# A change to a kernel

A Trainium2 kernel in raw Bass. Each change is traced through the code before it is run; then its result is given, and at the end why.

## The inputs

From the reference program:

~~~python
kernel_name = 'mk_perceiver_d2_seqx_r4_d91a01'
~~~

The reference program's inputs, by name, type and shape:

~~~text
x: float32 [2, 64, 256]
ctx_2048: float32 [2, 1024, 512]
L0_xattn_Wq: float32 [256, 1024]
L0_xattn_Wkv: float32 [512, 2048]
L0_xattn_null_kv: float32 [2, 64]
L0_xattn_Wout: float32 [1024, 256]
L0_xattn_ln_scale: float32 [256]
L0_xattn_ln_bias: float32 [256]
L0_attn_Wq: float32 [256, 256]
L0_attn_Wk: float32 [256, 256]
L0_attn_Wv: float32 [256, 256]
L0_attn_Wo: float32 [256, 256]
L0_attn_bo: float32 [256]
L0_attn_ln_g: float32 [256]
L0_attn_ln_b: float32 [256]
L0_attn_q_gamma: float32 [64]
L0_attn_k_gamma: float32 [64]
L0_ffn_gate_w1: float32 [256, 256]
L0_ffn_gate_b1: float32 [256]
L0_ffn_gate_w2: float32 [8, 256]
L0_ffn_gate_b2: float32 [8]
L0_ffn_W1: float32 [1024, 256]
L0_ffn_b1: float32 [1024]
L0_ffn_W2: float32 [256, 1024]
L0_ffn_b2: float32 [256]
L0_ffn_TW1: float32 [8, 1024, 256]
L0_ffn_Tb1: float32 [8, 1024]
L0_ffn_TW2: float32 [8, 256, 1024]
L0_ffn_Tb2: float32 [8, 256]
L1_xattn_w_qkv: float32 [768, 256]
L1_xattn_w_proj: float32 [256, 256]
L1_xattn_b_proj: float32 [256]
L1_attn_norm_w: float32 [256]
L1_attn_in_w: float32 [1288, 256]
L1_attn_conv_w: float32 [768, 4]
L1_attn_conv_b: float32 [768]
L1_attn_dt_bias: float32 [8]
L1_attn_A_log: float32 [8]
L1_attn_D_param: float32 [8]
L1_attn_gnorm_w: float32 [512]
L1_attn_out_w: float32 [256, 512]
L1_attn_scorer_w1: float32 [64, 256]
L1_attn_scorer_w2: float32 [1, 64]
L1_attn_summ_w: float32 [64, 256]
L1_attn_q_w: float32 [64, 256]
L1_attn_k_w: float32 [64, 64]
L1_attn_v_w: float32 [256, 64]
L1_attn_gate_w: float32 [256, 512]
L1_ffn_W1: float32 [8, 256, 1024]
L1_ffn_b1: float32 [8, 1024]
L1_ffn_W2: float32 [8, 1024, 256]
L1_ffn_b2: float32 [8, 256]
L1_ffn_Wr: float32 [256, 8]
L1_ffn_br: float32 [8]
~~~

## The kernel

This version passes the check below. Parts that the changes do not touch are left out, as marked.

~~~python
from contextlib import ExitStack
import concourse.bass as bass
import numpy as np
from concourse import mybir
ALU = mybir.AluOpType
ACT = mybir.ActivationFunctionType
F32 = mybir.dt.float32
F32R = mybir.dt.float32r
AX_X = mybir.AxisListType.X
P = 128
B, NQ, DIM = 2, 64, 256
TOK = B * NQ
NCTX, CTX = 1024, 512
KT = DIM // P
# ... lines 15 to 17 left out
INNER = H0 * DH0
PAIRS = H0 // 2
HA = 4
F, E = 1024, 8
FT = F // P
H1, DH1 = 16, 16
DIN, DST, NH, HD = 512, 128, 8, 64
CONV, TAPS = DIN + 2 * DST, 4
CHT = CONV // P
PAD = NQ + TAPS - 1
POOL, SD, RETDIM = 50, 64, 16
QUARTERS = [(hf, k) for hf in range(2) for k in range(KT)]
XM = [(part, hf, k) for hf in range(2) for part in range(2) for k in range(KT)]
XM_BANK = (1, 7, 2, 3, 6, 0, 1, 7)
XM_AT = [[XM.index((part, hf, k)) for hf, k in QUARTERS] for part in range(2)]
GIVEN_MOE = 7
UNIT = 2048
TERMS = ((0, 0), (0, 1), (1, 0))
UNITS = (["wq", "wk0", "wk1", "wv0", "wv1", "wout", "att", "f1b"] + [f"f1e{e}" for e in range(E)]
         + ["f2b"] + [f"f2e{e}" for e in range(E)] + ["xat", "mb1", "mb2", "mb3"]
         + [f"m1e{e}" for e in range(E)] + [f"m2e{e}" for e in range(E)])
SPLIT = [u for u in UNITS if u[:3] in ("f1e", "f2b", "f2e", "m1e", "m2e")]
RELEASE = {u: n + 1 for n, u in enumerate([u for u in UNITS if u not in SPLIT])}
HALF, SLOTS = UNIT // 2, 4
MOE0 = 2 * SPLIT.index("m1e0")
def half_of(u, n):
    return 2 * SPLIT.index(u) + n
def _made_by(maker_of, p):
    maker = maker_of(p)
    return maker, 1 + sum(1 for q in range(p) if maker_of(q) == maker)
def hi_maker(p):
    return "gpsimd" if MOE0 <= p < MOE0 + SLOTS else "scalar"
LO_SPLIT = 704
def lo_parts(p):
    if hi_maker(p) == "gpsimd":
        return {"gpsimd": (0, HALF)}
    if p < SLOTS:
        return {"vector": (0, HALF)}
    return {"vector": (0, LO_SPLIT), "gpsimd": (LO_SPLIT, HALF)}
def slot_free(p):
    if p < SLOTS:
        return "units_used", RELEASE["wout" if p < 2 else "att"]
    return half_used(p - SLOTS)
def hi_done(p):
    maker, n = _made_by(hi_maker, p)
    return "hi_by_" + maker, n
def lo_done(p):
    return [("lo_by_" + maker, sum(1 for q in range(p + 1) if maker in lo_parts(q))) for maker in lo_parts(p)]
def half_used(p):
    u = SPLIT[p // 2]
    if u[1] == "2" and p % 2:
        e = -1 if u == "f2b" else int(u[3:])
        return "y_ps", e + 2 if u[0] == "f" else E + 2 + e + 1
# ... lines 71 to 77 stand in the diff
def _lay(table, items):
    at = 0
    for name, n in items:
        table[name] = (at, at + n)
        at += n
    return at
NCONST = _lay(CONST, [("ident", P), ("neghalf", 1), ("ones", P), ("same", P), ("causal", P), ("tie", P), ("neg", P),
                      ("hmask", 8), ("dec", E), ("fold", NQ), ("headof", 2), ("sum4", 2 * 32),
                      ("ownhead", 32)])
NCOLS = _lay(COLS, [("gate_b1", KT), ("conv_w", CHT * TAPS), ("conv_b", CHT), ("nk", 1), ("gw2", KT * E),
                    ("wr", KT * E), ("D", DIN // P), ("gnorm_w", DIN // P)])
NVECS = _lay(VECS, [("ln_scale", DIM), ("ln_bias", DIM), ("ln_g", DIM), ("ln_b", DIM), ("bo", DIM),
                    ("qk_gamma", 2 * DH0), ("gate_b2", E), ("nv", DH0), ("b_proj", DIM), ("norm_w", DIM),
                    ("dt_bias", NH), ("A_log", NH), ("sw2", SD), ("br", E)])
BIAS1, BIAS2 = (0, F), (F, F + DIM)
NROWS = F + DIM
N_RSQRT, RSQRT_K, RSQRT_Q, RSQRT_PAIR = 10, 3, 4, 7
ROWT = B * PAIRS
GROUPS = ROWT // 2
CHUNKS, CHUNK = 16, 1024
TURN = PAIRS
SPLIT_BEHIND = {0: (4, 5), 1: (6,), 2: (7,), TURN + 1: (12, 13), TURN + 2: (14, 15)}
SPLIT_IN_OP = (8, 9, 10, 11)
STAGE = (0, 1, 2, 3, 0, 1, 4, 0, 1, 4, 0, 5, 1, 4, 0, 5)
QK_SET = (2, 1, 3, 2, 3, 2, 3, 3)
QK_AFTER = {j: 1 + max(i for i in range(j) if QK_SET[i] == QK_SET[j]) for j in range(3, PAIRS)}
LATE_KEYS = {r: r - 4 for r in range(4, 4 + PAIRS)}
def plan_places():
    last, plan = {}, []
    def put(unit, place, after=None):
        need = []
        before = last.get(place)
        if before in SPLIT:
            need += lo_done(half_of(before, 1))
        count = max(RELEASE.get(before, 0), RELEASE.get(after, 0))
        if count:
            need.append(("units_used", count))
        last[place] = unit
        plan.append((unit, place, need))
    for unit, place in zip(UNITS[:7], (0, 1, 2, 3, 2, 0, 1)):
        put(unit, place)
        if unit in ("wout", "att"):
            plan[-1][2].append(("ql_sb", PAIRS + (PAIRS // 2 if unit == "wout" else PAIRS)))
    cycle = list(range(NR, NR + NA + NB))
    units = UNITS[UNITS.index("f1b"):]
    freed = units.index("xat") + 1 + len(cycle)
    for n, unit in enumerate(units[:freed]):
        place = cycle[n % len(cycle)]
        put(unit, place, after="wout" if n < len(cycle) else None)
    for n in range(NC):
        put(units[freed + n], NR + NA + NB + n, after="xat")
    for n, unit in enumerate(units[freed + NC:]):
        put(unit, cycle[(freed + n) % len(cycle)])
# ... lines 131 to 147 left out
ONCE = {
    "tensor_made": [
        "null_ps", "out0_ps", "kA_ps", "qA_ps", "vA_ps", "qTA_ps", "kTA_ps", "simA_ps", "ptA_ps", "outA_ps", "gh_ps", "g_ps",
        "q1_ps", "k1_ps", "v1_ps", "rb_ps", "o1T_ps", "out1_ps", "xbc_ps", "dt_ps", "z_ps", "decay_ps", "G_ps",
        "xs_ps", "ym_ps", "y_tok_ps", "ssq_ps", "sc_ps", "pq_ps", "km_ps", "vm_ps", "lg_ps",
        "scT_ps", "rank_ps", "pmT_ps", "retT_ps", "ret_ps", "gate_ps", "route_ps", "maskT_ps"],
    "scalar_made": [
        "sqk_ready", "qr_sb", "sqq_ready", "qTA_sb", "kTA_sb", "simA_exp", "ptA_sb", "gT_sb", "xat_dup", "k1_sb", "rb_sb", "expA", "xbc_sbA", "dte",
# ... lines 156 to 162 left out
def perceiver_kernel(nc, x_in, ctx_in, ctxT_in, units_in, const_in, cols_in, vecs_in, rows_in, gate_in, out):
    with ExitStack() as stack:
# ... lines 165 to 167 left out
        def ev(name):
            if name not in names:
                names[name] = stack.enter_context(nc.semaphore(name))
            return names[name]
        ticked = {kind: [] for kind in ONCE}
        def made(name):
            kind = next(k for k, results in ONCE.items() if name in results)
            return ev(kind), ONCE[kind].index(name) + 1
        def tick(name):
            kind = next(k for k, results in ONCE.items() if name in results)
            ticked[kind].append(name)
            assert ticked[kind] == ONCE[kind][:len(ticked[kind])], "ONCE is not in the program's order"
            return ev(kind), 1
        with ExitStack() as pairs:
# ... lines 182 to 185 left out
            QP = pair("q_keys", CT, PAIRS, P)
# ... lines 187 to 199 left out
        work = sb("work", PAIRS * TOK)
# ... lines 201 to 207 left out
        xT = sb("xT", KT, TOK)
        vsb = sb("vsb", DIM)
# ... lines 210 to 227 left out
        def bank(n):
            return W[n // 2][:, 512 * (n % 2):512 * (n % 2) + 512]
# ... lines 230 to 235 left out
        null_s = cut(small, 48, B * PAIRS)
        negm = cut(small, 64, B * PAIRS)
# ... lines 238 to 243 left out
        selfmax = cut(small, 176, B * PAIRS)
        z1 = cut(small, 192, B * PAIRS, 2)
        z1s, rinv1 = cut(small, 224, B * PAIRS), cut(small, 240, B * PAIRS)
# ... lines 247 to 256 left out
        oT0 = cut(top, 2048, PAIRS, TOK)
# ... lines 258 to 261 left out
        QF = cut(work, 0, PAIRS, TOK)
        NVL = cut(vsb, 0, 2, DH0)
# ... lines 264 to 267 left out
        SA, PTA, SQ = cut(scr, 1536, HA, NQ), cut(scr, 1792, HA // 2, TOK), cut(scr, 2304, 2, DIM)
# ... lines 269 to 281 left out
        WDUP = cut(scr, 2048, KT, 2, 4, P)
        PT1 = [cut(scr, 2048 + 1152 * n, 9, TOK) for n in range(2)]
        SELF, K1 = cut(scr, 4352, B, PAIRS, NQ), cut(scr, 5376, 4, TOK)
# ... lines 285 to 306 left out
        def q_raw(j):
            at = PLACE["wq" if j < PAIRS // 2 else "wk0"] * UNIT + (j % (PAIRS // 2)) * CT * P
# ... lines 309 to 327 left out
        def _(sync):
# ... lines 329 to 350 left out
            for n in range(3, len(PLAN)):
                load(n)
                if PLAN[n][0] == "f2e0":
                    for b in range(B):
                        for jp, kh in ROWS_OF:
                            at = 64 * jp + 32 * kh
                            src = ctxT_in[b, 0:DIM, kh * 512:(kh + 1) * 512].rearrange("(m j p) k -> j p m k", j=2, p=32)
                            sync.dma_start(KEYS[at:at + 32, b], src[jp]).then_inc(ev("ctxT_in"), 16)
# ... lines 359 to 367 left out
        def _(pool):
            def load_chunk(n):
# ... lines 370 to 372 left out
                if STAGE[n] == 5 and not before:
                    pool.wait_ge(ev("qp_ps"), PAIRS)
# ... lines 375 to 417 left out
        def _(act):
            turned = [0]
            def keep_xT(ps):
                turned[0] += 1
                act.wait_ge(ev("xT_ps"), turned[0])
                act.copy(xT[:, :, :], ps[:, 0:DIM].rearrange("p (k t) -> p k t", k=KT)).then_inc(ev("xT_sb"), 1)
            def keep_w_hi(u, halves=(0, 1)):
                for p in [half_of(u, n) for n in halves]:
                    act.wait_ge(ev(f"place{PLACE[u]}"), LANDED[u])
                    act.wait_ge(ev(slot_free(p)[0]), slot_free(p)[1])
                    act.copy(w_slot(0, p), half_in(p)).then_inc(ev(hi_done(p)[0]), 1)
            def hidden(n, func):
# ... lines 430 to 436 left out
                for hf in range(2):
                    act.wait_ge(ev("uT_ps"), 2 * n + hf + 1)
                    act.copy(UTS[0][:, 4 * hf:4 * hf + 4, :], bank(6 + hf).rearrange("p (t m) -> p t m", t=4))\
                        .then_inc(ev("uh_sb"), 1)
            def keep_hi(n):
# ... lines 442 to 446 left out
                act.copy(chunk_of(n, 0), stage_of(n)).then_inc(ev("ctx_hi"), 1)
# ... lines 448 to 451 left out
            def keep_q(j):
                act.wait_ge(ev("qp_ps"), j + 1)
                act.copy(q_raw(j), q_keys(j, 1)).then_inc(ev("q_raw"), 1)
                act.copy(q_split(0, j), q_keys(j, 0)).then_inc(ev("qh_sb"), 1)
            def keep_first_q():
                act.wait_ge(ev("qp_ps"), 1)
                act.copy(q_split(0, 0), q_keys(0, 0)).then_inc(ev("qh_sb"), 1)
# ... lines 459 to 461 left out
                act.copy(q_raw(0), q_keys(0, 1)).then_inc(ev("q_raw"), 1)
            def keep_q_hi(j):
                act.wait_ge(ev("sim_done"), j + 1)
                act.wait_ge(ev("q_raw"), j + 1)
                act.copy(q_split(0, j), q_raw(j)).then_inc(ev("qh_sb"), 1)
            def keep_probs_hi(r):
                for c in range(2):
                    act.wait_ge(ev("pt_ps"), 2 * r + c + 1)
                    act.copy(PT[0][:, 4 * c:4 * c + 4, (r % 2) * P:(r % 2 + 1) * P],
                             bank(4 + c).rearrange("p (t m) -> p t m", t=4)).then_inc(ev("ph_sb"), 1)
            def keep_op(g):
                for c in range(CT):
# ... lines 474 to 478 left out
                    act.copy(op[g % 2][:, c], bank67("op_sb", CT * g + c)[:, 0:2 * P].rearrange("p (h q) -> p h q", h=4))\
# ... lines 480 to 506 left out
                for n in SPLIT_BEHIND.get(r, ()):
                    keep_hi(n)
                if r in LATE_KEYS:
                    keep_q_hi(LATE_KEYS[r])
            keep_op(GROUPS - 1)
            keep_xT(bank(1))
            act.wait_ge(*made("kA_ps"))
            act.activation(SQ[:, 0], bank(2)[:, 0:DIM], ACT.Square).then_inc(*tick("sqk_ready"))
            act.wait_ge(*made("qA_ps"))
            act.copy(QR, bank(3)[:, 0:DIM]).then_inc(*tick("qr_sb"))
            act.activation(SQ[:, 1], bank(3)[:, 0:DIM], ACT.Square).then_inc(*tick("sqq_ready"))
            act.wait_ge(*made("vA_ps"))
            act.copy(vsb[:, :], bank(6)[:, 0:DIM])
            act.copy(VSW, bank(7)[:, 0:DIM]).then_inc(ev("v_sb"), 1)
            act.wait_ge(*made("qTA_ps"))
            act.copy(QKT[:, 0:2], bank(4)[:, 0:DIM].rearrange("p (t m) -> p t m", t=2)).then_inc(*tick("qTA_sb"))
            act.wait_ge(*made("kTA_ps"))
            act.copy(QKT[:, 2:4], bank(5)[:, 0:DIM].rearrange("p (t m) -> p t m", t=2)).then_inc(*tick("kTA_sb"))
            act.wait_ge(*made("simA_max"))
            act.activation(SA, SA, ACT.Exp, scale=DH0 ** -0.5).then_inc(*tick("simA_exp"))
            keep_w_hi("f1e0", [0])
            act.wait_ge(*made("ptA_ps"))
            act.copy(PTA, bank(5)[:, 0:DIM].rearrange("p (t m) -> p t m", t=2)).then_inc(*tick("ptA_sb"))
            keep_xT(bank(0))
            keep_w_hi("f1e0", [1])
            keep_xT(bank(0))
            keep_w_hi("f1e1", [0])
            act.wait_ge(*made("gh_ps"))
            act.wait_ge(ev("cols_in"), 16)
            for o in range(KT):
                act.activation(HG[:, o, :], bank(1)[:, o * P:(o + 1) * P], ACT.Relu, bias=p_("gate_b1")[:, o:o + 1])\
                    .then_inc(ev("hg_ready"), 1)
            keep_w_hi("f1e1", [1])
            act.wait_ge(ev("gmix_ready"), 1)
            for e in range(E):
                for b in range(B):
                    act.mul(XS[0][:, e, :, b * NQ:(b + 1) * NQ], xT[:, :, b * NQ:(b + 1) * NQ], gmix[:, b, e:e + 1])\
                        .then_inc(ev("xh_ready"), 1)
                if e >= 2:
                    keep_w_hi(f"f1e{e}")
                if e == 2:
                    act.wait_ge(ev("gT_ps"), 1)
                    act.copy(GT[0:E + 1, :], bank(3)[0:E + 1, 0:TOK]).then_inc(*tick("gT_sb"))
            keep_w_hi("f2b")
            hidden(0, ACT.Gelu_apprx_tanh)
            for e in range(E):
                keep_w_hi(f"f2e{e}")
            act.wait_ge(ev(f"place{PLACE['xat']}"), LANDED["xat"])
            for k in range(KT):
                w = unit("xat")[:, k * 768:k * 768 + 512].rearrange("p (j d) -> p j d", d=32)
                ins = act.copy(WDUP[:, k].rearrange("p n m (j u d) -> p (n m j) u d", j=2, u=2), bc(w, 2, 2))
            ins.then_inc(*tick("xat_dup"))
            act.activation(z1[:, 0, 0:1], c_("neghalf"), ACT.Exp)
# ... lines 560 to 567 stand in the diff
                    q = r - 2
                    for n, (t, bk) in enumerate(((0, 4), (6, 7))):
                        act.wait_ge(ev("pt1_ps"), 3 * q + (1, 3)[n])
                        if q >= 2:
                            act.wait_ge(ev("pv1_ps"), q - 1)
                        act.copy(PT1[q % 2][:, t:t + 3, :], bank(bk)[:, 0:3 * P].rearrange("p (t m) -> p t m", t=3))\
                            .then_inc(ev("pt1_sbA"), 1)
                if r < ROWT:
                    b, j = r % 2, r // 2
                    m = b * PAIRS + j
                    act.wait_ge(ev("negm1_ready"), r + 1)
                    if r >= 4:
# ... lines 580 to 587 stand in the diff
            keep_xT(bank(0))
            act.wait_ge(*made("xbc_ps"))
            act.copy(XP[:, 4:6, :, TAPS - 1:], bank(3)[:, 0:2 * TOK].rearrange("p (t b q) -> p t b q", t=2, b=B))\
                .then_inc(*tick("xbc_sbA"))
            act.wait_ge(*made("xbc_sbA"))
            act.wait_ge(*made("xbc_sbV"))
            act.wait_ge(*made("dtn_ready"))
            act.activation(dte, dtn, ACT.Exp).then_inc(*tick("dte"))
            for t in range(CHT):
                act.activation(C1[:, t, :].rearrange("p (b q) -> p b q", b=B), XP[:, t, :, TAPS - 1:], ACT.Identity,
                               bias=p_("conv_b")[:, t:t + 1], scale=cw[:, t, TAPS - 1:TAPS]).then_inc(ev("tap3"), 1)
            act.wait_ge(*made("dte"))
            act.activation(dte, dte, ACT.Ln, bias=1.0).then_inc(*tick("dtl"))
            act.wait_ge(*made("z_ps"))
            act.activation(ZT, bank(4), ACT.Tanh, scale=0.5).then_inc(*tick("z_tanh"))
            act.wait_ge(*made("conv_done"))
            act.activation(TH, C1.rearrange("p t m -> p (t m)"), ACT.Tanh, scale=0.5).then_inc(*tick("conv_tanh"))
            act.wait_ge(*made("decay_ps"))
            act.copy(cums, bank(5)[:, 0:NH]).then_inc(*tick("cums"))
            act.wait_ge(*made("cums"))
            for h in range(NH):
                ex = act.activation(EX[:, h, :], W[1][:, h * TOK:(h + 1) * TOK], ACT.Exp, bias=cums[:, h:h + 1])
            ex.then_inc(*tick("ex_ready"))
            act.wait_ge(*made("G_ps"))
            act.mul(GM, bank(6)[:, 0:TOK], 0.25).then_inc(*tick("gm_ready"))
            act.wait_ge(*made("ya_ready"))
            act.activation(YSQ, YA, ACT.Square).then_inc(*tick("ysq_ready"))
            keep_xT(bank(0))
            act.wait_ge(*made("pq_ps"))
            act.copy(PQ[0:SD], bank(2)[0:SD, 0:2 * TOK].rearrange("p (n t) -> p n t", n=2)).then_inc(*tick("pq_sb"))
            act.wait_ge(*made("scz"))
            act.activation(sct, scz, ACT.Tanh, scale=0.5).then_inc(*tick("sct"))
            act.wait_ge(*made("km_ps"))
            act.copy(KM[0:SD, :], bank(3)[0:SD, 0:TOK]).then_inc(*tick("km_sb"))
            act.wait_ge(*made("vm_ps"))
            act.copy(VM, bank(4)[:, 0:DIM]).then_inc(*tick("vm_sb"))
            act.wait_ge(*made("lmax"))
            act.activation(PM, LG, ACT.Exp, bias=lmax, accum_out=zsum).then_inc(*tick("pm_exp"))
            act.wait_ge(*made("pmT_ps"))
            act.copy(PMT, bank(0)[:, 0:P]).then_inc(*tick("pmT_sb"))
            act.wait_ge(*made("retT_ps"))
            act.copy(RETT, bank(3)[:, 0:DIM].rearrange("p (k t) -> p k t", k=KT)).then_inc(*tick("retT_sb"))
            act.wait_ge(*made("gate_ps"))
            act.activation(GTH, bank(6)[:, 0:DIM], ACT.Tanh, scale=0.5).then_inc(*tick("gate_tanh"))
            keep_xT(bank(0))
            act.wait_ge(ev("xn_ready"), GIVEN_MOE)
            act.copy(HNS[0], hn[:, :]).then_inc(*tick("hn_hi"))
            act.wait_ge(*made("rneg"))
            act.activation(rl, rl, ACT.Exp, bias=rneg, accum_out=rz).then_inc(*tick("rz"))
            act.wait_ge(*made("maskT_ps"))
            act.copy(MASKT[0:E, :], bank(0)[0:E, 0:TOK]).then_inc(*tick("maskT_sb"))
            for n, (hf, k) in enumerate(QUARTERS):
                act.wait_ge(ev("xm_ps"), XM_AT[0][n] + 1)
                act.copy(XS[0][:, 4 * hf:4 * hf + 4, k, :], bank(XM_BANK[XM_AT[0][n]]).rearrange("p (e t) -> p e t", e=4))\
# ... lines 642 to 649 left out
        def _(dve):
            steps, asked, given = [0], [0], [0]
            def step(ins):
                steps[0] += 1
                ins.then_inc(ev("vector_step"), 1)
                dve.wait_ge(ev("vector_step"), steps[0])
            def rsqrt(ins, meanwhile=None):
                asked[0] += 1
                ins.then_inc(ev("var_ready"), 1)
# ... lines 659 to 670 left out
            def give(ins):
                given[0] += 1
                ins.then_inc(ev("xn_ready"), 1)
# ... lines 674 to 696 left out
            def keep_q_lo(b, j):
                dve.wait_ge(ev("qh_sb"), b * PAIRS + j + 1)
# ... lines 699 to 711 left out
            def softmax0(r):
                dve.wait_ge(ev("sim_done"), r + 1)
                step(dve.tensor_reduce(mx[:, r % 2:r % 2 + 1], W[r % 2][:, :], AX_X, ALU.max))
# ... lines 715 to 782 left out
            step(dve.tensor_reduce(ssq[:, 0:HA], SQ[:, 0].rearrange("p (h d) -> p h d", h=HA), AX_X, ALU.add))
# ... lines 784 to 789 left out
            step(dve.tensor_reduce(ssq[:, HA:], SQ[:, 1].rearrange("p (h d) -> p h d", h=HA), AX_X, ALU.add))
            rsqrt(dve.tensor_scalar(ssq[:, HA:], ssq[:, HA:], 1.0 / DH0, 1e-16, ALU.mult, ALU.max))
            dve.wait_ge(*made("simA_ps"))
            for m in range(2):
                ins = dve.tensor_reduce(smax[:, 2 * m:2 * m + 2], bank(m)[:, 0:2 * NQ].rearrange("p (i q) -> p i q", i=2),
                                        AX_X, ALU.max)
            step(ins)
            for h in range(HA):
                i, m = h // 2, h % 2
                ins = dve.tensor_scalar(SA[:, h], bank(m)[:, i * NQ:(i + 1) * NQ], smax[:, 2 * m + i:2 * m + i + 1],
                                        rqk[:, HA + h:HA + h + 1], ALU.subtract, ALU.mult)
            ins.then_inc(*tick("simA_max"))
            dve.wait_ge(*made("simA_exp"))
            step(dve.tensor_reduce(ssum, SA, AX_X, ALU.add))
# ... lines 804 to 811 left out
            dve.wait_ge(ev("hg_ready"), 2)
            step(dve.tensor_reduce(hmean, HG.rearrange("p k (b s) -> p k b s", b=B), AX_X, ALU.add))
            dve.wait_ge(ev("cols_in"), 16)
            dve.tensor_tensor(HM.rearrange("p k (b e) -> p k b e", b=B),
                              bc(p_("gw2").rearrange("p (k e) -> p k e", k=KT), 2, B), bc(hmean, 3, E), ALU.mult)\
                .then_inc(*tick("hm_ready"))
            keep_w_lo("f1e1", [1])
            dve.wait_ge(*made("g_ps"))
            dve.scalar_tensor_tensor(out=gmix, in0=bank(2)[:, 0:B * E].rearrange("p (b e) -> p b e", b=B),
                                     scalar=1.0 / NQ, in1=bc(v_("gate_b2"), 1, B), op0=ALU.mult, op1=ALU.add)\
                .then_inc(ev("gmix_ready"), 1)
            dve.wait_ge(ev("gmix_ready"), 1)
            for e in range(E):
                for b in range(B):
                    dve.wait_ge(ev("xh_ready"), B * e + b + 1)
                    dve.scalar_tensor_tensor(out=XS[1][:, e, :, b * NQ:(b + 1) * NQ], in0=xT[:, :, b * NQ:(b + 1) * NQ],
                                             scalar=gmix[:, b, e:e + 1], in1=f32(XS[0][:, e, :, b * NQ:(b + 1) * NQ]),
                                             op0=ALU.mult, op1=ALU.subtract).then_inc(ev("xl_ready"), 1)
                if e == 0:
                    dve.tensor_copy(gtok[0:NQ, 0:E], gmix[0:NQ, 0, :]).then_inc(ev("gtok_ready"), 1)
                    dve.tensor_copy(gtok[NQ:P, 0:E], gmix[NQ:P, 1, :]).then_inc(ev("gtok_ready"), 1)
                    dve.tensor_copy(gtok[:, E:E + 1], c_("ones")[:, 0:1]).then_inc(ev("gtok_ready"), 1)
                if e >= 2:
                    keep_w_lo(f"f1e{e}")
            keep_w_lo("f2b")
            use_hidden(0)
            for n in range(E + 1):
                if n < E:
                    keep_w_lo(f"f2e{n}")
                dve.wait_ge(ev("y_ps"), n + 1)
                if n == 0:
                    dve.tensor_tensor(x[:, :], bank(0)[:, 0:DIM], x[:, :], ALU.add).then_inc(ev("y_used"), 1)
                else:
                    dve.scalar_tensor_tensor(out=x[:, :], in0=bank(n % 4)[:, 0:DIM], scalar=gtok[:, n - 1:n],
                                             in1=x[:, :], op0=ALU.mult, op1=ALU.add).then_inc(ev("y_used"), 1)
                dve.wait_ge(ev("y_used"), n + 1)
            give(norm(x[:, :], hn[:, :], 1e-5))
            step(dve.tensor_tensor(x[:, :], x[:, :], v_("b_proj"), ALU.add))
            step(dve.tensor_reduce(hmask, c_("hmask").rearrange("p (g h) -> p h g", h=2), AX_X, ALU.add))
            dve.wait_ge(*made("q1_ps"))
            for b in range(B):
                q = bank(5).rearrange("p (m t) -> p m t", m=4)[:, :, b * NQ:(b + 1) * NQ]
                dve.tensor_tensor(QZ[:, :, b], bc(q, 2, 2), bc(bc(hmask, 1, 4), 3, NQ), ALU.mult)\
                    .then_inc(ev("qz_ready"), 1)
            for r in range(ROWT + 4):
                if r >= 7 and r % 4 == 3:
                    dve.wait_ge(ev("pv1_ps"), r - 3)
                    dve.tensor_copy(PV[:, r - 7:r - 3, :], bank(6).rearrange("p (r m) -> p r m", r=4))\
                        .then_inc(ev("pv1_sb"), 1)
                if r < ROWT:
                    m = (r % 2) * PAIRS + r // 2
                    dve.wait_ge(ev("sim1_done"), r + 1)
# ... lines 864 to 876 stand in the diff
                    q = r - 2
                    dve.wait_ge(ev("pt1_ps"), 3 * q + 2)
                    if q >= 2:
                        dve.wait_ge(ev("pv1_ps"), q - 1)
                    dve.tensor_copy(PT1[q % 2][:, 3:6, :], bank(5)[:, 0:3 * P].rearrange("p (t m) -> p t m", t=3))\
                        .then_inc(ev("pt1_sbV"), 1)
                if r == ROWT:
                    dve.wait_ge(ev("exp1_done"), ROWT)
                    step(dve.tensor_tensor(z1s, z1[:, :, 0], z1[:, :, 1], ALU.add))
                    step(dve.reciprocal(rinv1, z1s))
                    dve.tensor_tensor(RSEL, bc(rinv1, 2, 32), bc(c_("ownhead"), 1, ROWT), ALU.mult)\
                        .then_inc(*tick("rsel_ready"))
            dve.wait_ge(*made("rb_sb"))
            dve.wait_ge(*made("o1T_ps"))
            dve.tensor_tensor(OT1, bank(0)[:, 0:DIM].rearrange("p (i t) -> p i t", i=KT), RB, ALU.mult)\
                .then_inc(*tick("o1_ready"))
            dve.wait_ge(*made("out1_ps"))
            step(dve.tensor_tensor(x[:, :], bank(2)[:, 0:DIM], x[:, :], ALU.add))
            moments(x[:, :])
            step(dve.tensor_scalar(ve2[:, 0:1], mv[:, 1:2], 1e-5, None, ALU.add))
            rsqrt(twice_normed(ve2[:, 1:2], 1e-5),
                  lambda: dve.scalar_tensor_tensor(out=xn[:, :], in0=x[:, :], scalar=mv[:, 0:1], in1=v_("norm_w"),
                                                   op0=ALU.subtract, op1=ALU.mult))
            give(dve.tensor_scalar(xn[:, :], xn[:, :], rstd2[:, 1:2], None, ALU.mult))
            step(dve.tensor_scalar(hn[:, :], x[:, :], mv[:, 0:1], rstd2[:, 0:1], ALU.subtract, ALU.mult))
            step(dve.tensor_tensor(x[:, :], x[:, :], hn[:, :], ALU.add))
            dve.wait_ge(*made("xbc_ps"))
            dve.wait_ge(ev("xp_zero"), 1)
            dve.tensor_copy(XP[:, 0:4, :, TAPS - 1:], bank(2).rearrange("p (t b q) -> p t b q", t=4, b=B))\
                .then_inc(*tick("xbc_sbV"))
            dve.wait_ge(*made("dt_ps"))
            step(dve.tensor_tensor(dta, bank(5)[:, 0:NH], v_("dt_bias"), ALU.add))
            step(dve.tensor_scalar(dneg, dta, -1.0, None, ALU.mult))
            dve.tensor_tensor(dtn, dta, dneg, ALU.min).then_inc(*tick("dtn_ready"))
            step(dve.tensor_scalar(dtm, dta, 0.0, None, ALU.max))
            dve.wait_ge(*made("xbc_sbA"))
            for k in range(TAPS - 1):
                for t in range(CHT):
                    if k == 0:
                        dve.wait_ge(ev("tap3"), t + 1)
                    c1 = C1[:, t, :].rearrange("p (b q) -> p b q", b=B)
                    ins = dve.scalar_tensor_tensor(out=c1, in0=XP[:, t, :, k:k + NQ], scalar=cw[:, t, k:k + 1], in1=c1,
                                                   op0=ALU.mult, op1=ALU.add)
                    if k < TAPS - 2 and t == CHT - 1:
                        step(ins)
                if k == TAPS - 3:
                    dve.wait_ge(*made("dtl"))
                    step(dve.tensor_tensor(dt, dtm, dte, ALU.add))
                    step(dve.tensor_tensor(dtAn, dt, expA, ALU.mult))
                    dve.tensor_scalar(dtA, dtAn, -1.0, None, ALU.mult).then_inc(*tick("dtA_ready"))
            ins.then_inc(*tick("conv_done"))
            dve.wait_ge(*made("conv_tanh"))
# ... lines 929 to 980 left out
            dve.tensor_reduce(lmax, LG, AX_X, ALU.max, negate=True).then_inc(*tick("lmax"))
# ... lines 982 to 997 left out
            step(dve.tensor_reduce(rmax, rl, AX_X, ALU.max))
            step(dve.scalar_tensor_tensor(out=req, in0=rl, scalar=rmax, in1=c_("dec"), op0=ALU.is_equal, op1=ALU.mult))
            step(dve.tensor_reduce(rsel, req, AX_X, ALU.max))
# ... lines 1001 to 1017 left out
            for n in range(E + 1):
# ... lines 1019 to 1022 left out
                if n == 0:
                    ins = dve.scalar_tensor_tensor(out=x[:, :], in0=bank(0)[:, 0:DIM], scalar=gate, in1=x[:, :],
                                                   op0=ALU.mult, op1=ALU.add)
                else:
                    ins = dve.scalar_tensor_tensor(out=x[:, :], in0=bank(n % 4)[:, 0:DIM], scalar=mask[:, n - 1:n],
                                                   in1=x[:, :], op0=ALU.mult, op1=ALU.add)
                ins.then_inc(ev("y_used"), 1)
                dve.wait_ge(ev("y_used"), m + 1)
        @block.tensor
        def _(pe):
# ... lines 1033 to 1035 left out
            def stay_warm(n, times):
                for _ in range(times):
                    pe.matmul(bank(n)[:, 0:P], ident, ident, start=True, stop=True)
# ... lines 1039 to 1054 left out
            stay_warm(0, 3)
            wq = unit("wq").rearrange("p (k n) -> p k n", k=KT)
            need("wq")
            for j in range(PAIRS):
                for k in range(KT):
                    mm = pe.matmul(W[3][:, j * P:(j + 1) * P], wq[:, k, j * P:(j + 1) * P], xT[:, k, :],
# ... lines 1061 to 1085 left out
            def sim(r):
                b, j = r // PAIRS, r % PAIRS
# ... lines 1088 to 1119 left out
            def attend(g):
# ... lines 1121 to 1123 left out
                if g == 0:
                    pe.wait_ge(ev("ql_sb"), PAIRS)
                    pe.wait_ge(ev("q_raw"), PAIRS)
# ... lines 1127 to 1158 left out
            for r in range(ROWT + 1):
                if r < ROWT:
                    sim(r)
                if r == 0:
# ... lines 1163 to 1167 left out
                    for n in range(ROWT):
                        b, j = n // PAIRS, n % PAIRS
# ... lines 1170 to 1185 left out
            wo = unit("wout").rearrange("p (j n) -> p j n", j=PAIRS)
            def project_out(pairs):
                for j in pairs:
                    mm = pe.matmul(bank(0)[:, 0:DIM], oT0[:, j, :], wo[:, j, :], start=(j == 0), stop=(j == PAIRS - 1))
                    if j == PAIRS - 2:
# ... lines 1191 to 1194 left out
            project_out(range(PAIRS - 2))
# ... lines 1196 to 1198 left out
            project_out(range(PAIRS - 2, PAIRS)).then_inc(*tick("out0_ps"))
            stay_warm(3, 17)
# ... lines 1201 to 1204 left out
            for done, bk, lo in (("kA_ps", 2, DIM), ("qA_ps", 3, 0)):
                for k in range(KT):
                    mm = pe.matmul(bank(bk)[:, 0:DIM], xT[:, k, :], wa[:, k, lo:lo + DIM], start=(k == 0), stop=(k == KT - 1))
                mm.then_inc(*tick(done))
            for k in range(KT):
                pe.matmul(bank(6)[:, 0:DIM], xT[:, k, :], wa[:, k, 2 * DIM:], start=(k == 0), stop=(k == KT - 1))
            for k in range(KT):
                for b in range(B):
                    mm = pe.matmul(bank(7)[(1 - b) * NQ:(2 - b) * NQ, 0:DIM], xT[:, k, b * NQ:(b + 1) * NQ], wa[:, k, 2 * DIM:],
# ... lines 1214 to 1225 left out
            for h in range(HA):
                i, m = h // 2, h % 2
                rows = slice(m * DH0, (m + 1) * DH0)
                for b in range(B):
                    own = slice(b * NQ, (b + 1) * NQ)
                    mm = pe.matmul(bank(m)[own, i * NQ:(i + 1) * NQ], QKT[rows, i, own], QKT[rows, 2 + i, own],
                                   start=True, stop=True)
            mm.then_inc(*tick("simA_ps"))
            stay_warm(4, 12)
# ... lines 1235 to 1240 left out
            pe.wait_ge(ev("v_sb"), 1)
            for h in range(HA):
                i, m = h // 2, h % 2
                rows = slice(m * DH0, (m + 1) * DH0)
                for b in range(B):
                    v = vsb if b == m else VSW
# ... lines 1247 to 1249 left out
            for k in range(KT):
                mm = pe.matmul(bank(2)[:, 0:DIM], xT[:, k, :], wo[:, k, :], start=(k == 0), stop=(k == KT - 1))
            mm.then_inc(*tick("outA_ps"))
            stay_warm(3, 9)
            turn_x(bank(0), hn, let_go=True)
            pe.wait_ge(ev("gatew_in"), 16)
            for o in range(KT):
                for k in range(KT):
                    mm = pe.matmul(bank(1)[:, o * P:(o + 1) * P], gatew[:, k, o * P:(o + 1) * P], xT[:, k, :],
# ... lines 1259 to 1286 left out
            def base(hf):
                for k in range(KT):
                    mm = pe.matmul(bank(4 + hf), xT[:, k, :], w[:, k, hf * 512:(hf + 1) * 512], start=(k == 0), stop=False)
                return mm
            base(0)
            pe.wait_ge(*made("hm_ready"))
            for k in range(KT):
                mm = pe.matmul(bank(2)[:, 0:B * E], c_("ones"), HM[:, k, :], start=(k == 0), stop=(k == KT - 1))
            mm.then_inc(*tick("g_ps"))
            base(1).then_inc(ev("units_used"), 1)
            for e in range(E):
                pe.wait_ge(ev("xl_ready"), B * (e + 1))
                if e == E - 1:
                    pe.wait_ge(*made("gT_sb"))
                    pe.wait_ge(ev("rows_in"), 16)
                layer1(f"f1e{e}", e, GT[0:E + 1, :])
                if e == 0:
                    pe.wait_ge(ev("gtok_ready"), 3)
                    pe.transpose(bank(3)[0:E + 1, 0:P], gtok, ident).then_inc(ev("gT_ps"), 1)
            def turn_hidden(n):
                for hf in range(2):
                    pe.wait_ge(ev("u_ready"), 2 * n + hf + 1)
                    for t in range(4):
                        mm = pe.transpose(bank(6 + hf)[:, t * P:(t + 1) * P],
                                          U[:, (4 * hf + t) * P:(4 * hf + t + 1) * P], ident)
                    mm.then_inc(ev("uT_ps"), 1)
            def layer2(u, n):
                if n % (E + 1) >= 4:
                    pe.wait_ge(ev("y_used"), n - 3)
                def products(p):
                    if u in ("f2b", "m2e0"):
                        pe.wait_ge(ev("ul_sb"), 2 * (n // (E + 1)) + p % 2 + 1)
                    for t in range(4 * (p % 2), 4 * (p % 2) + 4):
                        for i, (a, z) in enumerate(TERMS):
                            mm = pe.matmul(bank(n % (E + 1) % 4)[:, 0:DIM], UTS[a][:, t, :],
                                           w_slot(z, p)[:, (t % 4) * DIM:(t % 4 + 1) * DIM], start=(t == 0 and i == 0),
                                           stop=(t == FT - 1 and i == 2 and u != "f2b"))
                    return mm
                return split_products(u, products)
            turn_hidden(0)
            layer2("f2b", 0)
            pe.matmul(bank(0)[:, 0:DIM], GT[0:E + 1, :], bias_rows[0:E + 1, F:], start=False, stop=True)\
                .then_inc(ev("y_ps"), 1)
            for e in range(E):
                layer2(f"f2e{e}", e + 1).then_inc(ev("y_ps"), 1)
            stay_warm(5, 11)
            turn_x(bank(4), hn)
            need("xat")
            pe.wait_ge(*made("xat_dup"))
            wx = unit("xat")[:, 0:KT * 768].rearrange("p (k n) -> p k n", k=KT)
            wp = unit("xat")[:, KT * 768:].rearrange("p (k n) -> p k n", k=KT)
            for n, bk in enumerate((5, 7)):
                for m in range(4):
                    for k in range(KT):
# ... lines 1341 to 1349 stand in the diff
                    pe.wait_ge(ev("qz_ready"), r + 1)
                if r >= 2:
                    pe.wait_ge(ev("exp1_done"), r - 1)
                for kh in range(2):
                    at = 64 * (j % 2) + 32 * kh
                    mm = pe.matmul(W[r % 2][:, kh * 512:(kh + 1) * 512],
                                   QZ[at:at + 32, j // 2, b].rearrange("p h q -> p (h q)"),
                                   KEYS[at:at + 32, b, j // 2, :], start=True, stop=True)
# ... lines 1358 to 1368 stand in the diff
                    mm = pe.matmul(bank(SELF_BANK[b][j % 2])[:, m * NQ:(m + 1) * NQ],
# ... lines 1370 to 1382 stand in the diff
                    mm.then_inc(ev("pt1_ps"), 1)
            def attend1(r):
                b, j = r % 2, r // 2
                pe.wait_ge(ev("pt1_sbA"), 2 * (r + 1))
                pe.wait_ge(ev("pt1_sbV"), r + 1)
                if r >= 4 and r % 4 == 0:
                    pe.wait_ge(ev("pv1_sb"), r // 4)
                for t in range(9):
                    v = ctxN[:, b, t, 32 * j:32 * j + 32] if t < 8 else vsb[:, 32 * j:32 * j + 32]
                    at = 32 * (t % 4)
                    mm = pe.matmul(bank(6)[at:at + 32, (r % 4) * P:(r % 4 + 1) * P], v, PT1[r % 2][:, t, :],
                                   start=(t < 4), stop=(t > 4))
                mm.then_inc(ev("pv1_ps"), 1)
            for r in range(2, ROWT + 3):
                if r < ROWT:
                    sim1(r)
                if 2 <= r < ROWT + 2:
                    turn1(r - 2)
                if r >= 3:
                    attend1(r - 3)
            pe.wait_ge(*made("rsel_ready"))
            blocks = [(i, b) for i in range(KT) for b in range(B)]
            for n, (i, b) in enumerate(blocks):
                for jj in range(4):
                    mm = pe.matmul(bank(1)[32 * jj:32 * jj + 32, n * NQ:(n + 1) * NQ], RSEL[:, b * PAIRS + 4 * i + jj, :],
                                   c_("fold"), start=True, stop=True)
            mm.then_inc(*tick("rb_ps"))
            pe.wait_ge(ev("pv1_sb"), ROWT // 4)
            sum4 = c_("sum4").rearrange("p (h m) -> p h m", h=2)
            for n, (i, b) in enumerate(blocks):
                for hh in range(2):
                    for jj in range(4):
                        mm = pe.matmul(bank(0)[32 * jj:32 * jj + 32, n * NQ:(n + 1) * NQ], sum4[:, hh, :],
                                       PV[:, 2 * (4 * i + jj) + b, hh * NQ:(hh + 1) * NQ],
                                       start=(hh == 0), stop=(hh == 1))
            mm.then_inc(*tick("o1T_ps"))
            pe.wait_ge(*made("o1_ready"))
            for k in range(KT):
                mm = pe.matmul(bank(2)[:, 0:DIM], OT1[:, k, :], wp[:, k, :], start=(k == 0), stop=(k == KT - 1))
            mm.then_inc(*tick("out1_ps"))
            stay_warm(3, 12)
            turn_x(bank(0), xn, let_go=True)
            need("mb1")
            wx = unit("mb1")[:, 0:KT * CONV].rearrange("p (k n) -> p k n", k=KT)
            wd = unit("mb1")[:, KT * CONV:KT * (CONV + NH)].rearrange("p (k n) -> p k n", k=KT)
            need("mb2")
            wz = unit("mb2")[:, 0:KT * DIN].rearrange("p (k n) -> p k n", k=KT)
            wo2 = unit("mb2")[:, KT * DIN:].rearrange("p (k n) -> p k n", k=DIN // P)
            need("mb3")
            w3 = unit("mb3")
            for t in range(CHT):
                for k in range(KT):
                    mm = pe.matmul(W[1][:, t * P:(t + 1) * P], wx[:, k, t * P:(t + 1) * P], xT[:, k, :],
                                   start=(k == 0), stop=(k == KT - 1))
            mm.then_inc(*tick("xbc_ps"))
            for k in range(KT):
                mm = pe.matmul(bank(5)[:, 0:NH], xT[:, k, :], wd[:, k, :], start=(k == 0), stop=(k == KT - 1))
            mm.then_inc(*tick("dt_ps"))
            for t in range(4):
                for k in range(KT):
                    mm = pe.matmul(bank(4)[:, t * P:(t + 1) * P], wz[:, k, t * P:(t + 1) * P], xT[:, k, :],
# ... lines 1444 to 1451 left out
            stay_warm(6, 12)
# ... lines 1453 to 1457 left out
            stay_warm(6, 6)
# ... lines 1459 to 1463 left out
            stay_warm(0, 9)
# ... lines 1465 to 1470 left out
            stay_warm(0, 6)
# ... lines 1472 to 1479 left out
            stay_warm(3, 7)
# ... lines 1481 to 1487 left out
            for k in range(KT):
                mm = pe.matmul(bank(1)[:, 0:SD], xT[:, k, :], sw1[:, k, :], start=(k == 0), stop=(k == KT - 1))
            mm.then_inc(*tick("sc_ps"))
            for n, w in enumerate((summ, qw)):
                for k in range(KT):
                    mm = pe.matmul(bank(2)[0:SD, n * P:(n + 1) * P], w[:, k, :], xT[:, k, :],
                                   start=(k == 0), stop=(k == KT - 1))
            mm.then_inc(*tick("pq_ps"))
            for k in range(KT):
                pe.matmul(bank(6)[:, 0:DIM], xT[:, k, :], gw2[:, k, :], start=(k == 0), stop=False)
# ... lines 1498 to 1502 left out
            stay_warm(7, 2)
            pe.wait_ge(*made("scb_ready"))
            pe.transpose(bank(7)[:, 0:P], SCB, ident).then_inc(*tick("scT_ps"))
            stay_warm(0, 5)
            pe.wait_ge(*made("cmp_ready"))
            pe.matmul(bank(1)[:, 0:P], c_("ones"), CMP, start=True, stop=True).then_inc(*tick("rank_ps"))
            stay_warm(3, 10)
# ... lines 1510 to 1521 left out
            stay_warm(5, 14)
            turn_x(bank(0), hn, let_go=True)
            wr = p_("wr").rearrange("p (k e) -> p k e", k=KT)
            for k in range(KT):
                mm = pe.matmul(bank(1)[:, 0:E], xT[:, k, :], wr[:, k, :], start=(k == 0), stop=(k == KT - 1))
            mm.then_inc(*tick("route_ps"))
            stay_warm(4, 5)
# ... lines 1529 to 1629 left out
~~~

## The check

Each version is built for the chip and then run in the instruction-level simulator with its race detector on. The run must end, and the outputs must be finite and agree with the reference within bounds. A version can fail by a data race, a semaphore race, a deadlock, NaN or inf, wrong values, a read of memory that it has not written, or a refusal by the build. The simulator fills memory that was never written with NaN and refuses most reads of bytes that still belong to an earlier tile.

## Change 1, to the kernel above

~~~diff
--- before.py
+++ after.py
@@ -71,7 +71,7 @@
     return "w_used", 1 + sum(1 for q in range(p) if not (SPLIT[q // 2][1] == "2" and q % 2))
 NR, NA, NB, NC = 4, 5, 3, 4
 ROWS_OF = [(jp, kh) for jp in range(2) for kh in range(2)]
-SELF_BANK = ((4, 6), (7, 5))
+SELF_BANK = ((4, 7), (5, 6))
 CONST = {}
 COLS = {}
 VECS = {}
@@ -560,8 +560,16 @@
             keep_xT(bank(4))
             act.wait_ge(*made("k1_ps"))
             act.copy(K1, bank(7).rearrange("p (m t) -> p m t", m=4)).then_inc(*tick("k1_sb"))
-            act.wait_ge(*made("v1_ps"))
-            act.copy(vsb[:, :], bank(6)[:, 0:DIM]).then_inc(ev("v_sb"), 1)
+            def keep_own(b, jp):
+                if jp == 1:
+                    act.wait_ge(ev("self_ps"), b + 1)
+                else:
+                    act.wait_ge(ev("own_max"), b + 1)
+                act.copy(SELF[:, b].rearrange("p (m j) q -> p m j q", j=2)[:, :, jp, :],
+                         bank(SELF_BANK[b][jp])[:, 0:4 * NQ].rearrange("p (m q) -> p m q", m=4)).then_inc(ev("self_sb"), 1)
+            for jp in (1, 0):
+                keep_own(0, jp)
+            act.wait_ge(ev("self_sb"), 2)
             act.wait_ge(ev("pads_zero"), 4)
             for r in range(ROWT + 2):
                 if r >= 2:
@@ -580,8 +588,15 @@
                         act.wait_ge(ev("pt1_ps"), 3 * (r - 3))
                     act.activation(probs1[:, r % 4, 0:NCTX], W[r % 2][:, :], ACT.Exp, bias=negm[:, m:m + 1],
                                    accum_out=z1[:, m, 0:1])
+                    if r == 1:
+                        act.wait_ge(ev("self_sb"), 4)
                     act.activation(probs1[:, r % 4, NCTX + NQ * b:NCTX + NQ * (b + 1)], SELF[:, b, j, :], ACT.Exp,
                                    bias=negm[:, m:m + 1], accum_out=z1[:, m, 1:2]).then_inc(ev("exp1_done"), 1)
+                    if r == 0:
+                        act.wait_ge(*made("v1_ps"))
+                        act.copy(vsb[:, :], bank(7)[:, 0:DIM]).then_inc(ev("v_sb"), 1)
+                        for jp in (1, 0):
+                            keep_own(1, jp)
             act.wait_ge(*made("rb_ps"))
             act.copy(RB, bank(1)[:, 0:DIM].rearrange("p (i t) -> p i t", i=KT)).then_inc(*tick("rb_sb"))
             act.activation(expA, v_("A_log"), ACT.Exp).then_inc(*tick("expA"))
@@ -864,13 +879,12 @@
                     step(dve.tensor_reduce(mx[:, r % 2:r % 2 + 1], W[r % 2][:, :], AX_X, ALU.max))
                     if r < B:
                         dve.wait_ge(ev("self_ps"), r + 1)
-                        own = SELF[:, r].rearrange("p (m j) q -> p m j q", j=2)
-                        for jp in range(2):
-                            ins = dve.tensor_copy(own[:, :, jp, :],
-                                                  bank(SELF_BANK[r][jp])[:, 0:4 * NQ].rearrange("p (m q) -> p m q", m=4))
-                        ins.then_inc(ev("self_sb"), 1)
-                        dve.wait_ge(ev("self_sb"), r + 1)
-                        step(dve.tensor_reduce(selfmax[:, r * PAIRS:(r + 1) * PAIRS], SELF[:, r], AX_X, ALU.max))
+                        top_of = selfmax[:, r * PAIRS:(r + 1) * PAIRS].rearrange("p (m j) -> p m j", j=2)
+                        own = [bank(SELF_BANK[r][jp])[:, 0:4 * NQ].rearrange("p (m q) -> p m q", m=4) for jp in range(2)]
+                        dve.tensor_reduce(top_of[:, :, 0], own[0], AX_X, ALU.max).then_inc(ev("own_max"), 1)
+                        dve.wait_ge(ev("self_sb"), 2 * r + 1)
+                        step(dve.tensor_reduce(top_of[:, :, 1], own[1], AX_X, ALU.max))
+                        dve.wait_ge(ev("own_max"), r + 1)
                     dve.tensor_scalar(negm[:, m:m + 1], mx[:, r % 2:r % 2 + 1], selfmax[:, m:m + 1], -1.0, ALU.max, ALU.mult)\
                         .then_inc(ev("negm1_ready"), 1)
                 if 2 <= r < ROWT + 2:
@@ -1341,9 +1355,6 @@
                         mm = pe.matmul(bank(bk)[:, m * P:(m + 1) * P], WDUP[:, k, n, m, :], xT[:, k, :],
                                        start=(k == 0), stop=(k == KT - 1))
                 mm.then_inc(*tick(("q1_ps", "k1_ps")[n]))
-            for k in range(KT):
-                mm = pe.matmul(bank(6)[:, 0:DIM], xT[:, k, :], wx[:, k, 512:768], start=(k == 0), stop=(k == KT - 1))
-            mm.then_inc(*tick("v1_ps"))
             def sim1(r):
                 b, j = r % 2, r // 2
                 if r < 2:
@@ -1358,11 +1369,7 @@
                 mm.then_inc(ev("sim1_done"), 1)
             pe.wait_ge(ev("ctxT_in"), 16 * B * len(ROWS_OF))
             pe.wait_ge(ev("ctxN_in"), 16 * B)
-            pe.wait_ge(*made("k1_sb"))
-            for b in range(B):
-                sim1(b)
-                if b == 0:
-                    pe.wait_ge(ev("v_sb"), 2)
+            def own_scores(b):
                 pe.wait_ge(ev("qz_ready"), B)
                 for j in range(PAIRS):
                     m, at = j // 2, 64 * (j % 2)
@@ -1370,13 +1377,25 @@
                                    QZ[at:at + 32, m, b].rearrange("p h q -> p (h q)"),
                                    K1[at:at + 32, m, b * NQ:(b + 1) * NQ], start=True, stop=True)
                 mm.then_inc(ev("self_ps"), 1)
+            sim1(0)
+            pe.wait_ge(*made("k1_sb"))
+            own_scores(0)
+            sim1(1)
+            own_scores(1)
+            pe.wait_ge(ev("self_sb"), 2)
+            for k in range(KT):
+                mm = pe.matmul(bank(7)[:, 0:DIM], xT[:, k, :], wx[:, k, 512:768], start=(k == 0), stop=(k == KT - 1))
+            mm.then_inc(*tick("v1_ps"))
+            stay_warm(4, 5)
             def turn1(r):
                 pe.wait_ge(ev("exp1_done"), r + 1)
                 for c in range(3):
                     if r >= 1:
                         pe.wait_ge(ev(("pt1_sbA", "pt1_sbV")[c % 2]), (2 * r if c != 1 else r))
-                    elif c == 0:
-                        pe.wait_ge(ev("self_sb"), 2)
+                    elif c == 1:
+                        pe.wait_ge(ev("self_sb"), 4)
+                    elif c == 2:
+                        pe.wait_ge(ev("v_sb"), 2)
                     for t in range(3):
                         mm = pe.transpose(bank((4, 5, 7)[c])[:, t * P:(t + 1) * P],
                                           probs1[:, r % 4, (3 * c + t) * P:(3 * c + t + 1) * P], ident)
~~~

### Trace

1. The hunks, in order.
 - `SELF_BANK` goes from `((4, 6), (7, 5))` to `((4, 7), (5, 6))`. The own scores of b=0 go to banks 4 and 7, those of b=1 to banks 5 and 6.
 - ACT, before its loop: the `v1_ps` copy is removed, `keep_own(b, jp)` is added (copies a PSUM bank to `SELF`, increments `self_sb`), it is called for b=0 with jp 1 then 0, and a wait `self_sb` ≥ 2 follows.
 - ACT, in its loop: a wait `self_sb` ≥ 4 at r=1. After the exps of r=0 come the `v1_ps` wait, the copy of bank 7 to `vsb`, and `keep_own(1, 1)` and `keep_own(1, 0)`.
 - DVE: its copies to `SELF` go. It reduces both PSUM banks directly into `selfmax`, with new semaphore `own_max` and a wait on `self_sb`.
 - PE, first hunk: the v product into bank 6 is removed from its early place.
 - PE, second and third hunks: the block becomes `own_scores(b)`, interleaved with `sim1`. The v product now goes to bank 7 after `self_sb` ≥ 2, and `stay_warm(4, 5)` follows.
 - PE, `turn1(0)`: bank 5 waits for `self_sb` ≥ 4 and bank 7 for `v_sb` ≥ 2. The bank 4 wait on `self_sb` goes.

2. PE up to the first own scores. The q product is in bank 5 and the k product in bank 7. `sim1(0)` waits `qz_ready` and writes `W[0]`, banks 0 and 1. `pe.wait_ge(*made("k1_sb"))` then holds PE until ACT has copied bank 7 to `K1`. `own_scores(0)` writes bank 4 (j even) and bank 7 (j odd), 4 × 64 = 256 columns each, and raises `self_ps` to 1. Could bank 4 still be read by `keep_xT(bank(4))`? That copy precedes the `K1` copy on ACT, whose queue is strict FIFO, and the q and k products consume `xT`, which that copy fills. The exact wait in `turn_x` is left out. Nothing printed shows a fault here.

3. PE from there to the v product. `sim1(1)` writes `W[1]`, banks 2 and 3, waiting only `qz_ready` ≥ 2, since the `exp1_done` wait starts at r=2. `own_scores(1)` writes banks 5 and 6. Bank 5 held the q product, which DVE reads into `QZ`; `pe.wait_ge(ev("qz_ready"), B)` closes that. Bank 6 was last used for `turn_hidden`, long since consumed by the layer-2 products. `self_ps` is 2. Next come `pe.wait_ge(ev("self_sb"), 2)` and the matmul into `bank(7)[:, 0:DIM]`.

4. Who increments `self_sb`? Only ACT, in `keep_own`.
 - `keep_own(0, 1)` waits `self_ps` ≥ 1, reads bank 7, `self_sb` = 1.
 - `keep_own(0, 0)` waits `own_max` ≥ 1, reads bank 4, `self_sb` = 2.
 So the value 2 says that ACT has finished both banks, and that whatever raised `own_max` to 1 has finished.

5. DVE at r=0. After `sim1_done` ≥ 1 and `self_ps` ≥ 1 it runs the reduce of `own[0]`, bank 4, with `.then_inc(ev("own_max"), 1)`. It then waits `self_sb` ≥ 2·0+1 = 1 and runs `step(dve.tensor_reduce(top_of[:, :, 1], own[1], AX_X, ALU.max))`, where `own[1]` is `bank(SELF_BANK[0][1])`, bank 7, columns 0:256. Its completion raises only `vector_step`, on which DVE itself waits.

6. Is DVE's read of bank 7 ordered before PE's v write to bank 7? PE waits `self_sb` ≥ 2. Backwards, that is `keep_own(0, 0)`, which needs `own_max` ≥ 1, DVE's *first* reduce. The second reduce is not in that chain. Once `self_sb` is 1 and `own_max` is 1, ACT's copy of bank 4 and DVE's reduce of bank 7 run side by side, and the end of the ACT copy alone releases PE.

7. Does another wait on PE's path cover it? Before the v matmul, PE waits on `ctxT_in`, `ctxN_in`, `qz_ready`, `k1_sb` and `self_sb`. All but the last are met earlier or independently of the second reduce. `negm1_ready` 1 follows that reduce, but it is awaited only by ACT inside the loop, after the wait `self_sb` ≥ 2 that ACT's own prior increments satisfy. `exp1_done` reaches PE only in `turn1(0)` and `sim1(2)`, after the v product.

8. Size of the overlap. Both accesses cover all partitions and columns 0:256 of bank 7. The Trainium skill's PSUM page says the hardware does not arbitrate between a TensorE write and a VectorE read on the same bank and quadrant: it raises a collision, and the reader mostly gets wrong data. ACT's copy and DVE's reduce each handle 256 elements per partition from about the same moment, so the two ends lie close together. Even on a favourable schedule nothing orders them. This is a data race.

9. Remaining places: `stay_warm(4, 5)` writes bank 4. DVE's reduce of bank 4 precedes `own_max` 1, hence `keep_own(0, 0)`, hence `self_sb` 2, which PE has already waited for. Ordered.

10. b=1: DVE reads bank 5, `own_max` becomes 2, and `keep_own(1, 0)` reads bank 5 after it. `keep_own(1, 1)` reads bank 6 and makes `self_sb` 3, which DVE awaits as 2·1+1 before reading bank 6. `turn1(0)` overwrites bank 5 after `self_sb` ≥ 4, which covers both bank 5 readers. Bank 6 is next written by `attend1(0)`, which PE issues at r=3 after `sim1(3)`. That needs `exp1_done` ≥ 2, hence `negm1_ready` 2, hence DVE's second reduce. The b=1 pair therefore has the link that b=0 lacks.

11. Deadlock? ACT before its loop needs `self_ps` 1 and `own_max` 1, and both come from PE and DVE with no need of ACT's loop. At r=0 ACT waits `v1_ps`, for which PE needs `self_sb` 2, already given. Then `self_ps` 2 and `own_max` 2 need `sim1_done` 2, already issued by PE. DVE at r=1 needs `self_sb` 3 from ACT's `keep_own(1, 1)`, which comes before `keep_own(1, 0)`. No cycle.

12. Semaphores and legality. `own_max` has DVE as its only incrementer and `self_sb` has ACT. The `tick` order keeps q1, k1, v1. Each DVE reduce has one PSUM input and an SBUF output, and PSUM writes come only from TensorE. The second `v_sb` count still comes from the `vsb` copy. Nothing here fails.

13. Weighing: one fault stands, the unordered DVE read and PE write of bank 7 for b=0. It is present on every schedule as a missing ordering, and the race detector should report it before wrong values are compared. The forecast is a data race at the v product.

Verdict before the run: it fails with a data race (chance of passing: 4 in 100).

### Result

The version failed with a data race.

~~~text
PsumBankConflict: PSUM bank conflict (core 0): PE WRITE(W3) and the earlier DVE READ(W3) both use PSUM bank 7, partitions 0-31, and nothing orders them: the earlier instruction is DVE instruction #272 and engine PE is only synchronized with DVE instructions through #271.
Prior Instruction I-1737 : DVE TensorReduce wait:S[self_sb]>=1 out=[dt.float32@small_set+177:[[320, 128], [2, 4]]] in=[dt.float32@W3_set+512:[[1024, 128], [64, 4], [1, 64]]] op=AluOpType.max axis=AxisListType.X  update:S[vector_step]++1
Current Instruction I-4434 :  PE Matmult wait:S[self_sb]>=2 out=[dt.float32@W3_set+512:[[1024, 128], [1, 256]]] in=[dt.float32@arena_set+4608:[[10240, 128], [1, 256]], dt.float32@xT_set:[[256, 128], [1, 128]]] start_tensor_calc=True stop_tensor_calc=False tile_size=(128, 128) tile_position=(0, 0) 
~~~

## Trying a fix

Step 6 found this: I-1737 (DVE #272) is the bank 7 reduce of b=0, raising only `vector_step`. PE's v product, I-4434, waits `self_sb` ≥ 2, reaching only #271. PE needs that reduce's completion; `negm1_ready` ≥ 1 follows it through `step`.

~~~diff
--- before.py
+++ after.py
@@ -1384,4 +1384,5 @@
             own_scores(1)
             pe.wait_ge(ev("self_sb"), 2)
+            pe.wait_ge(ev("negm1_ready"), 1)
             for k in range(KT):
                 mm = pe.matmul(bank(7)[:, 0:DIM], xT[:, k, :], wx[:, k, 512:768], start=(k == 0), stop=(k == KT - 1))
~~~

DVE raises `negm1_ready` to 1 only after `step` has seen the bank 7 reduce end, so the v product is ordered after both readers. DVE needs only `sim1(0)`, `own_scores(0)` and ACT's copies before the loop for that, so no cycle arises. The second increment follows `self_sb` 3, hence ACT's wait for the first. Steps 9 and 10 cover the other banks. What remains is a fault in the left-out lines that this one hid. Chance of passing: 89 in 100.

The patched version passed the check.

The pass confirms that bank 7's missing link was DVE's second reduce for b=0; the patched version was not run on a chip. The patch cures the fault: `negm1_ready` also covers the short `tensor_scalar` behind it, and the v product can no longer overlap that reduce. An increment on the reduce itself, awaited by PE, would serve too. Of the two `keep_own` copies before ACT's loop, DVE at r=0 needs only `keep_own(0, 1)`; `own_scores(0)` also needs the `K1` copy.

## Why change 1 failed

The deciding rule is on the Trainium skill's PSUM page: a TensorE write and a VectorE read on one bank and quadrant must be kept apart by a semaphore. A run on the chip could raise the collision error and read wrong maxima (not run). Before the change, DVE did both copies and raised `self_sb` after the last, `turn1(0)` waited for that, and the v product used bank 6.

The trace in hindsight. Step 6 decided it, and step 7 rightly excluded the other waits. A loose phrase stands in step 11: "`self_ps` 2 and `own_max` 2 need `sim1_done` 2". Of the two, only `own_max` 2 waits on that semaphore; `self_ps` 2 is raised by `own_scores(1)`, which follows `sim1(1)` by PE's program order. The no-cycle finding is unaffected. Step 3 is loose too where it has bank 6 consumed by the layer-2 products: those products read `UTS`, not the bank itself.

Step 8's "the two ends lie close together" is an estimate with no measured time. Step 2 left the exact wait in `turn_x` unseen. The failing run stopped at bank 7, so it did not test the later overwrites of banks 5 and 6 in step 10. The patched version ran past that point and passed, which agrees with steps 9 to 12. No second fault showed.

To carry over. When a PSUM bank that is read by more than one engine is written again, trace the writer's wait back to the completion of each reader separately; a semaphore raised by one reader covers the other only if its increment follows that other's end.
